# Layer-0 fused edge loop: tensor-engine order of shared PSUM banks, scaled fp16 weight totals with a range check, and zeroing of the totals in the fallback path

A Trainium2 kernel in raw Bass, reviewed for correctness before it was run.

## The reference

~~~python
import numpy as np
import jax
import jax.numpy as jnp
def _softmax(x, axis=-1):
    return jax.nn.softmax(x, axis=axis)
def _gelu(x):
    return jax.nn.gelu(x, approximate=True)
def _silu(x):
    return jax.nn.silu(x)
def _sigmoid(x):
    return jax.nn.sigmoid(x)
def _layernorm(x, axis=-1, eps=1e-05):
    m = jnp.mean(x, axis=axis, keepdims=True)
    v = jnp.var(x, axis=axis, keepdims=True)
    return (x - m) / jnp.sqrt(v + eps)
def _scatter_add(tgt, idx, src, axis=0):
    return tgt.at[idx].add(src)
def _segment_sum(src, seg, n):
    return jax.ops.segment_sum(src, seg, n)
kernel_name = 'mk_gnn_preln_d2_gnn_r8_b5db53'
def setup_inputs(seed: int=0):
    np.random.seed(seed)
    _w = jnp.asarray
    def _rec_inputs():
        import jax
        import jax.numpy as jnp
        _gk = jax.random.key(seed)
        x = -0.0007083 + 1.001 * jax.random.normal(jax.random.fold_in(_gk, 1), (6250, 48), jnp.float32)
        _s = jax.random.randint(jax.random.fold_in(_gk, 2), (100000,), 0, 6250, jnp.int32)
        _d = jax.random.randint(jax.random.fold_in(_gk, 3), (100000,), 0, 6250, jnp.int32)
        _loop = jnp.arange(6250, dtype=jnp.int32)
        src = jnp.concatenate([_s, _d, _loop])
        dst = jnp.concatenate([_d, _s, _loop])
        _o = jnp.argsort(dst, stable=True)
        src = src[_o]
        dst = dst[_o]
        edge_attr_40 = jax.random.uniform(jax.random.fold_in(_gk, 12), (206250, 40), jnp.float32, 0.0, 1)
        edge_weight = jax.random.uniform(jax.random.fold_in(_gk, 14), (206250,), jnp.float32, 0.0, 6.99999)
        node_type_119 = jax.random.randint(jax.random.fold_in(_gk, 15), (6250,), 0, 119, jnp.int32)
        node_vec = jax.random.uniform(jax.random.fold_in(_gk, 16), (6250,), jnp.float32, 0.0, 1.49999)
        return (x, src, dst, edge_attr_40, edge_weight, node_type_119, node_vec)
    x, src, dst, edge_attr_40, edge_weight, node_type_119, node_vec = _rec_inputs()
    def _L0_gnn_setup():
        import jax, jax.numpy as jnp
        import numpy as np
        CUTOFF = 6.0
        LN_EPS = 1e-05
        key = jax.random.key(seed)
        ks = jax.random.split(key, 16)
        N, E, H, R, NEL, G = (6250, 100000, 48, 40, 119, 32)
        inp = {'h': jax.random.normal(ks[0], (N, H), jnp.float32), 'edge_index': jax.random.randint(ks[1], (2, E), 0, N, jnp.int64), 'edge_attr': jax.random.uniform(ks[2], (E, R), jnp.float32), 'distances': jax.random.uniform(ks[3], (E,), jnp.float32) * 7.0, 'atom_z': jax.random.randint(ks[4], (N,), 0, NEL, jnp.int64), 'node_mult': jax.random.uniform(ks[5], (N,), jnp.float32) + 0.5, 'batch': jnp.zeros((N,), jnp.int64), 'W1': jax.random.normal(ks[6], (H, R), jnp.float32) / np.sqrt(R), 'b1': jax.random.normal(ks[7], (H,), jnp.float32) * 0.01, 'W2': jax.random.normal(ks[8], (H, H), jnp.float32) / np.sqrt(H), 'b2': jax.random.normal(ks[9], (H,), jnp.float32) * 0.01, 'emb': jax.random.normal(ks[10], (NEL, G), jnp.float32) * 0.01, 'adaptW': jax.random.normal(ks[11], (G, G), jnp.float32) * 0.01, 'gamma': jnp.ones((H,), jnp.float32), 'beta': jnp.zeros((H,), jnp.float32)}
        return inp
    _L0_gnn_all = _L0_gnn_setup()
    _L0_gnn_in = {k: v for k, v in _L0_gnn_all.items() if k in ('W1', 'b1', 'W2', 'b2', 'emb', 'adaptW', 'gamma', 'beta')}
    del _L0_gnn_all
    def _L1_gnn_setup():
        import jax, jax.numpy as jnp
        import numpy as np
        N = 12500
        E = 200000
        D = 48
        K = 5
        ALPHA = 0.8
        key = jax.random.key(seed)
        k1, k2 = jax.random.split(key)
        x = jax.random.normal(k1, (N, D), dtype=jnp.float32)
        edge_index = jax.random.randint(k2, (2, E), 0, N, dtype=jnp.int32)
        return {'x': x, 'edge_index': edge_index}
    _L1_gnn_all = _L1_gnn_setup()
    _L1_gnn_in = {k: v for k, v in _L1_gnn_all.items() if k in ()}
    del _L1_gnn_all
    return {'x': x, 'src': src, 'dst': dst, 'edge_attr_40': edge_attr_40, 'edge_weight': edge_weight, 'node_type_119': node_type_119, 'node_vec': node_vec, 'L0_gnn_W1': _L0_gnn_in['W1'], 'L0_gnn_b1': _L0_gnn_in['b1'], 'L0_gnn_W2': _L0_gnn_in['W2'], 'L0_gnn_b2': _L0_gnn_in['b2'], 'L0_gnn_emb': _L0_gnn_in['emb'], 'L0_gnn_adaptW': _L0_gnn_in['adaptW'], 'L0_gnn_gamma': _L0_gnn_in['gamma'], 'L0_gnn_beta': _L0_gnn_in['beta']}
def reference(x, src, dst, edge_attr_40, edge_weight, node_type_119, node_vec, L0_gnn_W1, L0_gnn_b1, L0_gnn_W2, L0_gnn_b2, L0_gnn_emb, L0_gnn_adaptW, L0_gnn_gamma, L0_gnn_beta):
    import jax
    import jax.numpy as jnp
    def _L0_gnn_ref(h, edge_index, edge_attr, distances, atom_z, node_mult, batch, W1, b1, W2, b2, emb, adaptW, gamma, beta):
        import jax, jax.numpy as jnp
        import numpy as np
        CUTOFF = 6.0
        LN_EPS = 1e-05
        src, dst = (edge_index[0], edge_index[1])
        N = h.shape[0]
        gate = jax.nn.silu(edge_attr @ W1.T + b1) @ W2.T + b2
        ei = emb[atom_z[src]]
        ej = emb[atom_z[dst]]
        adapt_logit = jnp.sum(ei * (ej @ adaptW.T), axis=-1, keepdims=True)
        gate = gate + adapt_logit
        cw = jnp.where(distances < CUTOFF, 0.5 * (jnp.cos(jnp.pi * distances / CUTOFF) + 1.0), 0.0)
        mj = node_mult[dst]
        msg = gate * h[dst] * (cw * mj)[:, None]
        agg = jax.ops.segment_sum(msg, src, num_segments=N)
        tot = jax.ops.segment_sum(mj, src, num_segments=N)
        agg = agg / jnp.clip(tot, 1e-08, None)[:, None]
        x = h + agg
        mu = jnp.mean(x, axis=-1, keepdims=True)
        var = jnp.mean(jnp.square(x - mu), axis=-1, keepdims=True)
        return (x - mu) / jnp.sqrt(var + LN_EPS) * gamma + beta
    def _L1_gnn_ref(x, edge_index):
        import jax, jax.numpy as jnp
        import numpy as np
        N = 12500
        E = 200000
        D = 48
        K = 5
        ALPHA = 0.8
        n = x.shape[0]
        loops = jnp.arange(n, dtype=edge_index.dtype)
        row = jnp.concatenate([edge_index[0], loops])
        col = jnp.concatenate([edge_index[1], loops])
        deg = jax.ops.segment_sum(jnp.ones(row.shape, x.dtype), col, num_segments=n)
        dinv = jnp.where(deg > 0, jax.lax.rsqrt(deg), jnp.zeros((), x.dtype))
        w = dinv[row] * dinv[col]
        def step(h, _):
            m = jax.ops.segment_sum(w[:, None] * h[row], col, num_segments=n)
            h = (1.0 - ALPHA) * m + ALPHA * x
            return (h, None)
        h, _ = jax.lax.scan(step, x, None, length=K)
        return h
    edge_index = jnp.stack([src, dst])
    batch0 = jnp.zeros((6250,), jnp.int32)
    h = jnp.maximum(_layernorm(x, axis=-1), 0.0)
    x = x + _L0_gnn_ref(h, edge_index, edge_attr_40, edge_weight, node_type_119, node_vec, batch0, L0_gnn_W1, L0_gnn_b1, L0_gnn_W2, L0_gnn_b2, L0_gnn_emb, L0_gnn_adaptW, L0_gnn_gamma, L0_gnn_beta)
    h = jnp.maximum(_layernorm(x, axis=-1), 0.0)
    x = x + _L1_gnn_ref(h, edge_index)
    return x
_drawn_inputs = setup_inputs
def setup_inputs(seed=0):
    import zlib
    import numpy as np
    out = dict(_drawn_inputs(seed))
    spreads = {'L0_gnn_gamma': (1.0, 0.2), 'L0_gnn_beta': (0.0, 0.1)}
    factors = {'edge_attr_40': 5.208,
     'edge_weight': 4.29,
     'node_vec': 6.027,
     'L0_gnn_b1': 183.919,
     'L0_gnn_b2': 64.0,
     'L0_gnn_emb': 64.0,
     'L0_gnn_adaptW': 64.0}
    for name, (base, spread) in spreads.items():
        noise = np.random.default_rng([zlib.crc32(name.encode()), seed]).standard_normal(out[name].shape)
        drawn = base * np.exp(spread * noise) if base else spread * noise
        out[name] = jnp.asarray(drawn.astype(out[name].dtype))
    for name, factor in factors.items():
        out[name] = (out[name] * factor).astype(out[name].dtype)
    return out
~~~

## The kernel before

This version passed the check below.

Parts that the change does not touch are left out, as marked.

~~~python
from contextlib import ExitStack
import concourse.bass as bass
from concourse import mybir
F32, I32, F16 = mybir.dt.float32, mybir.dt.int32, mybir.dt.float16
ALU, ACT, AX = mybir.AluOpType, mybir.ActivationFunctionType, mybir.AxisListType
P = 128
N, H, R, G, T, E = 6250, 48, 40, 32, 119, 206250
TILES = -(-N // P)
NPAD = TILES * P
CHUNKS = 16 * -(-E // (16 * P))
EPAD = CHUNKS * P
QUADS = CHUNKS // 4
BATCH = 8
BATCHES = CHUNKS // BATCH
ROOM = 2 * P
PAIRS = BATCHES // 2
IDS = 3
DUMP = NPAD
ROWS = NPAD + P
W = 64
DW = 96
STEPS = 5
GD = 8
GCOLS = GD * TILES
GROUPS = NPAD // GD
GPB = P // GD
TURN, DEPTH = 2, 4
XP = GPB // TURN // 2
XC = NPAD // XP
FLIPS = -(-TILES // 4)
GT = -(-GROUPS // P)
RE = 32
WROWS = 12
WCH = WROWS * RE // P
ROWS_E = EPAD // RE
EROWS = ROWS_E + 16
EXACT = 15
SCALE = 4096.0
RING = 7
F8, U8 = mybir.dt.float8e4, mybir.dt.uint8
ALPHA = 0.8
CUTOFF = 6.0
EPS = 1e-5
PI = 3.141592653589793
def gnn_kernel(nc, x, src, dst, dist, attr, attr_t, mult_n, types, w1t, b1, w2e, emb, emb_t, adapt_t, gamma, beta,
               edge_rows, dst_first, out):
    ctx = ExitStack()
    with ctx:
        stage = [ctx]
        def sb(name, shape, dt=F32):
            return stage[0].enter_context(nc.sbuf_tensor(name, shape, dt))
        def pb(name, shape):
            return stage[0].enter_context(nc.psum_tensor(name, shape, F32))
        def sem(name):
            return ctx.enter_context(nc.semaphore(name))
        def tiles(ap):
            return ap.rearrange("(t p) c -> p t c", p=P)
        by_dst = nc.dram_tensor("by_dst", [NPAD, DW], F32, kind="Internal")
        by_src = nc.dram_tensor("by_src", [NPAD, G], F32, kind="Internal")
        u_tab = nc.dram_tensor("u_tab", [NPAD, H], F32, kind="Internal")
        sums = [nc.dram_tensor(f"sums{r}", [ROWS, W], F32, kind="Internal") for r in range(4)]
        counts_d = nc.dram_tensor("counts_d", [TILES, P, TILES * P], U8, kind="Internal")
# ... lines 63 to 98 left out
        s_tab = sem("s_tab")
        s_dve = sem("s_dve")
        a_idx, a_seg, a_at, a_h, a_hid, a_gate, a_gath, a_msg, a_sum, a_out, a_dve, a_mg = (
            sem("a_" + n) for n in ("idx", "seg", "at", "h", "hid", "gate", "gath", "msg", "sum", "out", "dve", "mg"))
        b_idx, b_seg, b_eq, b_sum, b_out, b_dve = (
            sem("b_" + n) for n in ("idx", "seg", "eq", "sum", "out", "dve"))
        b_gath = [sem(f"b_gath{p}") for p in range(STEPS + 1)]
        b_add = [sem(f"b_add{p}") for p in range(STEPS + 1)]
        s_add = sem("s_add")
        s_mark = sem("s_mark")
        s_turn = sem("s_turn")
        s_go = sem("s_go")
        s_mark2 = sem("s_mark2")
        s_ones = sem("s_ones")
        s_back = sem("s_back")
        b_back = sem("b_back")
        b_used = sem("b_used")
        b_u = sem("b_u")
        c_load, c_idx, c_win, c_key, c_tr, c_trc, c_dve, c_one, c_cnt, c_took, c_free, c_degc, c_sum = (
            sem("c_" + n) for n in ("load", "idx", "win", "key", "tr", "trc", "dve", "one", "cnt", "took", "free", "degc", "sum"))
        c_stored = [sem(f"c_stored{k}") for k in range(2)]
        c_over, c_over2 = sem("c_over"), sem("c_over2")
        c_turn, c_mark, c_io = sem("c_turn"), sem("c_mark"), sem("c_io")
        d_in = [sem(f"d_in{j}") for j in range(RING)]
        d_lo, d_bank = ([sem(f"d_{n}{k}") for k in range(2)] for n in ("lo", "bank"))
        d_free, d_u, d_turn, d_dve, d_sq, d_ac = (sem("d_" + n) for n in ("free", "u", "turn", "dve", "sq", "ac"))
        s_fin = sem("s_fin")
        s_outd = sem("s_outd")
        r_keep, r_rank, r_io = (sem("r_" + n) for n in ("keep", "rank", "io"))
        p_hot, p_pay, p_tr, p_atc, p_pc = (sem("p_" + n) for n in ("hot", "pay", "tr", "atc", "pc"))
        p_gath = [sem(f"p_gath{b}") for b in range(2)]
        c_flip, c_flipc, c_tot = (sem("c_" + n) for n in ("flip", "flipc", "tot"))
        count = [0]
        variances = [0]
        TURNS = GPB // TURN
        TPP = TURNS // 2
        def at(i, n=1):
            return slice(i, i + n) if isinstance(i, int) else bass.ds(i, n)
        def either(engine, flag, if_so, if_not):
            way = engine.value_load(flag[:], min_val=0, max_val=1)
            with engine.If(way > 0):
# ... lines 140 to 142 left out
        def layernorm(dve, to, tmp, rstd, scale_shift=None):
            V = nc.vector
# ... lines 145 to 165 left out
        def gather_ids(dve, bufs, sums_zeroed_or_added, value, col, by_dst_too, segments, ready):
            gi_s, gi_d, seg = bufs[0:3]
            V = nc.vector
# ... lines 169 to 173 left out
        def merge(dve, bufs, seg_across, n, chain, base, ids_ready, eq_ready):
            _, _, seg, same, before, nbef, away, sidx, ps_seg = bufs
            V = nc.vector
            dve.wait_ge(seg_across, n + 1)
            dve.wait_ge(ids_ready, n + 1)
            V.tensor_tensor(same[:], ps_seg[:], seg[:].unsqueeze(2).to_broadcast([P, 4, P]), ALU.is_equal).then_inc(chain, 1)
            V.tensor_tensor(away[:], dump[:], seg[:], ALU.subtract)
            dve.wait_ge(chain, base + 1)
            V.tensor_tensor(before[:], same[:], tri[:].unsqueeze(1).to_broadcast([P, 4, P]), ALU.mult).then_inc(chain, 1)
            dve.wait_ge(chain, base + 2)
            V.tensor_reduce(nbef[:], before[:], AX.X, ALU.add).then_inc(chain, 1)
            dve.wait_ge(chain, base + 3)
            V.scalar_tensor_tensor(away[:], nbef[:], 0.0, away[:], ALU.is_gt, ALU.mult).then_inc(chain, 1)
            dve.wait_ge(chain, base + 4)
            ins = V.tensor_tensor(sidx, away[:], seg[:], ALU.add)
            if eq_ready is not None:
                ins.then_inc(eq_ready, 1)
        def ids_across(pe, ps_seg, seg, ready, n, done):
            pe.wait_ge(ready, n)
            for c in range(4):
                last = nc.tensor.matmul(ps_seg[:, c, :], seg[:, c:c + 1].to_broadcast([P, P]), ident[:],
                                        start=True, stop=True)
            last.then_inc(done, 1)
        def zero_sums(pool, zero, signal):
            for r in range(4):
                pool.dma_start(sums[r].rearrange("(p t) c -> p (t c)", p=P), zero[:]).then_inc(signal, 16)
        long = ctx.enter_context(ExitStack())
        stage[0] = long
        gstart_f = sb("gstart_f", [P, GT])
        widx = sb("widx", [P, GT, WROWS], I32)
        NW = GT * WROWS * RE
        win = sb("win", [P, GT, WROWS, 2 * RE], I32)
        with ExitStack() as st:
            stage[0] = st
            first_i = sb("first_i", [P, ROWS_E], I32)
            first_f = first_i[:].bitcast(F32)
            junk = sb("junk", [P, ROWS_E], F16)
# ... lines 211 to 215 left out
            mult = sb("mult", [P, TILES, 1])
            zt = sb("zt", [T, NPAD], I32)
            zhot = zt[:].bitcast(F32)
            etab = sb("etab", [T, 2 * G])
# ... lines 220 to 251 left out
            def _(pool):
                pool.iota(gstart[:], [[P * GD, GT]], base=0, channel_multiplier=GD).then_inc(c_io, 1)
                pool.iota(widx[:, 0, :], [[1, WROWS]], base=0, channel_multiplier=0).then_inc(c_io, 1)
                pool.iota(pidx[:], [[0, 1]], base=0, channel_multiplier=1).then_inc(s_const, 1)
                pool.memset(ident[:], 0.0).then_inc(s_const, 1)
# ... lines 257 to 290 left out
            def _(dve):
                V = nc.vector
# ... lines 293 to 295 left out
                link(V.memset(drow[:], 0.0))
                dve.wait_ge(c_io, 2)
                V.tensor_copy(jrow[:], widx[:, 0, :])
                link(V.tensor_copy(gstart_f[:], gstart[:]))
# ... lines 300 to 320 left out
                link(V.tensor_scalar(zhot, zt[:], float(T - 1), None, ALU.min))
                link(V.tensor_scalar(zhot, zhot, pidx_f[0:T, :], None, ALU.is_equal))
                dve.wait_ge(s_e2, 1)
                V.tensor_copy(etab[:, G:2 * G], ps_e[0:T, 0:G]).then_inc(s_e2c, 1)
# ... lines 325 to 332 left out
                V.tensor_copy(drow[:, :, H:H + G], zz[:, :, G:2 * G]).then_inc(s_rows, 1)
                V.memset(tmp[:], 1.0).then_inc(s_rows, 1)
        with ExitStack() as both:
            stage[0] = both
            e_low = sb("e_low", [P, WCH, GT * P])
            e_key = sb("e_key", [P, WCH, GT * P])
            cols = sb("cols", [P, GCOLS], F16)
            place = sb("place", [P, BATCHES, BATCH])
            facts = sb("facts", [P, CHUNKS, 8], F16)
            most = sb("most", [P, 1])
            over = sb("over", [P, TILES, XP])
            over2 = sb("over2", [P, XP])
            minus = sb("minus", [P, 1])
            onesf = sb("onesf", [P, P])
            zero16 = sb("zero16", [P, P], F16)
            ident16 = sb("ident16", [P, P], F16)
            mult_hl = sb("mult_hl", [P, TILES, 2], F16)
            with ExitStack() as st:
                stage[0] = st
                parts = sb("parts", [P, 2 * NW], I32)
                low_i, tile_i = (parts[:, h * NW:(h + 1) * NW].rearrange("p (t j e) -> p t j e", t=GT, j=WROWS) for h in range(2))
                low_f, tile_f = (parts[:, h * NW:(h + 1) * NW].bitcast(F32).rearrange("p (t e) -> p t e", t=GT) for h in range(2))
                key = sb("key", [P, GT, WROWS * RE])
                mult1 = sb("mult1", [P, TILES])
                rel = e_low[:].rearrange("p c g -> p (c g)").rearrange("p (t e) -> p t e", t=GT)
                cols_i = sb("cols_i", [P, GCOLS], I32)
                keep = sb("keep", [P, CHUNKS], F16)
                keep_b = keep[:].rearrange("p (b i) -> p b i", i=BATCH)
                ids_i = sb("ids_i", [P, CHUNKS], I32)
                bits = sb("bits", [P, CHUNKS], I32)
                below = sb("below", [P, P], F16)
                ones16 = sb("ones16", [P, P], F16)
                banks = [pb(f"rank{k}", [P, 512]) for k in range(5)]
                ps_tr = [pb(f"ps_tr{k}", [P, 4, P]) for k in range(2)]
                NTR = GT * WCH * 2
                block = st.enter_context(nc.Block())
                @block.sync
                def _(sp):
                    sp.dma_start(mult1[:], mult_n).then_inc(c_load, 16)
                @block.gpsimd
                def _(pool):
                    pool.iota(cols_i[:], [[1, GCOLS]], base=0, channel_multiplier=0).then_inc(c_io, 1)
                    pool.iota(ids_i[:], [[1, CHUNKS]], base=0, channel_multiplier=0).then_inc(r_io, 1)
                    pool.memset(below[:], 1.0).then_inc(r_io, 1)
# ... lines 377 to 404 left out
                def _(dve):
                    V = nc.vector
                    link = lambda ins: dve_link(dve, ins)
                    V.memset(ones16[:], 1.0)
                    V.memset(minus[:], -float(EXACT))
                    V.memset(onesf[:], 1.0)
                    V.memset(zero16[:], 0.0)
                    V.memset(over[:], 0.0)
                    dve.wait_ge(c_io, 3)
                    V.tensor_copy(cols[:], cols_i[:])
                    V.tensor_copy(ident16[:], ident[:])
                    dve.wait_ge(c_load, 32)
                    link(V.tensor_copy(mult_hl[:, :, 0], mult1[:]))
                    V.tensor_tensor(mult_hl[:, :, 1], mult1[:], mult_hl[:, :, 0], ALU.subtract)
                    V.tensor_scalar(keep[:], cut[:], 0.0, None, ALU.not_equal).then_inc(r_keep, 1)
                    dve.wait_ge(r_io, 3)
                    V.tensor_copy(facts[:, :, 0], ids_i[:])
                    link(V.tensor_copy(facts[:, :, 3], pidx_f[:].to_broadcast([P, CHUNKS])))
                    for k, ids in enumerate((src_f, dst_f)):
                        link(V.tensor_copy(ids_i[:], ids[:]))
                        link(V.tensor_scalar(bits[:], ids_i[:], 7, None, ALU.logical_shift_right))
                        link(V.tensor_copy(facts[:, :, 1 + k], bits[:]))
# ... lines 427 to 431 left out
                    for k in range(BATCH // 2):
                        V.scalar_tensor_tensor(place[:, :, 2 * k:2 * k + 2].rearrange("p b i -> p i b"),
                                               banks[k][:, 0:2 * BATCHES].rearrange("p (i b) -> p i b", i=2), 1.0,
                                               keep_b[:, :, 2 * k:2 * k + 2].rearrange("p b i -> p i b"), ALU.add, ALU.mult)
                    link(V.tensor_reduce(most[:], banks[4][:, 0:BATCHES], AX.X, ALU.max))
                    link(V.tensor_scalar(place[:], place[:], -1.0, None, ALU.add))
                    link(V.tensor_scalar(most[:], most[:], float(ROOM), None, ALU.is_le))
# ... lines 439 to 446 left out
                    link(V.tensor_tensor(rel, rel, gstart_f[:].unsqueeze(2).to_broadcast([P, GT, WROWS * RE]), ALU.subtract))
                    V.scalar_tensor_tensor(key[:], rel, float(TILES), tile_f, ALU.mult, ALU.add).then_inc(c_key, 1)
                    n = 0
                    for k in range(NTR // 3):
# ... lines 451 to 455 left out
                    dve.wait_ge(c_trc, NTR // 3)
            stage[0] = both
            hot_low = sb("hot_low", [P, DEPTH, TURN * WCH, P], F16)
            hot_key = sb("hot_key", [P, DEPTH, TURN * WCH, GCOLS], F16)
            full = sb("full", [P, 2, TILES, P], F8)
            flip = sb("flip", [P, 2, 4 * P], F16)
            deg1 = sb("deg1", [P, FLIPS])
            deg_parts = sb("deg_parts", [P, TILES, FLIPS])
            spare = sb("spare", [P, NPAD], F16)[:]
            check2 = sb("check2", [P, 2])
            ok2 = sb("ok2", [P, 2])
            w1s = sb("w1s", [R, H])
            b1s = sb("b1s", [H, 1])
            w2s = sb("w2s", [H + 1, H])
            attr_sb = sb("attr_sb", [R, 4 * P])
            hid = sb("hid", [H + 1, 4 * P])
            hot = sb("hot", [P, 2 * BATCH, ROOM], F16)
            moved = sb("moved", [P, 4, 8])
            kept_f = sb("kept_f", [P, 4, IDS])
            kept = sb("kept", [P, 2, 4, IDS], I32)
            cut_k = sb("cut_k", [P, 2, 4, 1])
            seg_k = sb("seg_k", [P, 2, 4])
            ag = sb("ag", [P, 2, 4, R])
            dg = sb("dg", [P, 2, 4, DW])
# ... lines 480 to 485 left out
            hmc = sb("hmc", [P, 4, H])
            ad = sb("ad", [P, 4, G])
            ads = sb("ads", [P, 4, 1])
            gate_a = sb("gate_a", [P, 4, H])
            msg = sb("msg", [P, 4, H])
            outrow = sb("outrow", [P, 2, 4, W])
            counts = [pb(f"counts{k}", [P, 512]) for k in range(2 * TURN)]
            ps_tot = pb("ps_tot", [P, 512])[:, 0:2 * TILES]
            ps_flip = pb("ps_flip", [P, 512])
            ps_ok = ps_flip[:, 0:2]
            bank_x, bank_y = pb("bank_x", [P, 512]), pb("bank_y", [P, 512])
            ps_seg = bank_x[:].rearrange("p (c e) -> p c e", c=4)
            ps_gate = bank_x[:, 0:4 * H].rearrange("p (c h) -> p c h", c=4)
            ps_moved = bank_y[:, 0:32].rearrange("p (c k) -> p c k", c=4)
            ps_at = bank_y[:].rearrange("p (c e) -> p c e", c=4)
            ps_h = bank_y
            ps_sum = bank_y[:, 0:4 * H].rearrange("p (c h) -> p c h", c=4)
            def gathered(q, b):
                return q * 96 + (96 if b else 192)
            def over_all(engine, turn, point):
                def block_(b, slot, first):
                    for t in range(TURNS):
                        turn(b, slot, first, t)
                        point(b * 2 + t // TPP, t // TPP, t % TPP, True)
                block_(0, 0, True)
# ... lines 511 to 519 left out
            def _(sp):
# ... lines 521 to 523 left out
                sp.sem_inc(c_free, 1)
                def turn(b, slot, first, t):
                    if t == TURNS - 1:
                        sp.wait_ge(c_took, b * TURNS + TURNS)
# ... lines 528 to 536 left out
            def _(pool):
                def gathers(q, b):
                    pool.wait_ge(a_idx, q + 1)
                    pool.sem_inc(s_mark, 1)
                    for c in range(4):
# ... lines 542 to 544 left out
                def point(q, b, k, more):
                    if k < TPP - 1:
                        return
                    if more:
                        gathers(q + 1, 1 - b)
                    pool.wait_ge(a_out, q + 1)
                    pool.wait_ge(s_add, q * 64 + 64)
                    pool.sem_inc(s_mark, 1)
# ... lines 553 to 559 left out
            def _(act):
                def turn(b, slot, first, t):
                    n = b * TURNS + t
                    if not first and 0 < 2 * t - 1 < FLIPS:
# ... lines 564 to 578 left out
                def take_flip(b, j):
                    n = min(4, TILES - 4 * j) * P
                    act.wait_ge(c_flip, b * FLIPS + (j + 1))
                    nc.scalar.activation(flip[:, j % 2, 0:n], ps_flip[:, 0:n], ACT.Copy, accum_out=deg1[:, j:j + 1]).then_inc(c_flipc, 1)
                    if j == FLIPS - 1:
                        act.wait_ge(c_flipc, b * FLIPS + FLIPS)
# ... lines 585 to 594 left out
                def point(q, b, k, more):
# ... lines 596 to 600 left out
                    if k == 3:
                        act.wait_ge(a_sum, q + 1)
                        nc.scalar.activation(outrow[:, b, :, 0:H], ps_sum, ACT.Copy).then_inc(a_out, 1)
                act.wait_ge(s_load, 16 * (len(loads) + 3))
                over_all(act, turn, point)
# ... lines 606 to 610 left out
            def _(pe):
# ... lines 612 to 616 left out
                def flips(b, slot, j):
# ... lines 618 to 627 left out
                    if j > 0:
                        weigh(b, j - 1)
                def turn(b, slot, first, t):
                    n = b * TURNS + t
                    if not first and 0 < 2 * t - 1 <= FLIPS:
                        flips(b - 1, 1 - slot, 2 * t - 1)
                    pe.wait_ge(c_one, n + 1)
                    if not (first and t < 2):
                        pe.wait_ge(c_took, n - 1)
                    for g in range(TURN):
# ... lines 638 to 640 left out
                    last.then_inc(c_cnt, 1)
                    if not first and 2 * t <= FLIPS:
                        flips(b - 1, 1 - slot, 2 * t)
                def move(q):
                    pe.wait_ge(p_hot, q + 1)
                    for c in range(4):
                        for i in range(BATCH):
                            k = (c // 2) * BATCH + i
                            last = nc.tensor.matmul(ps_moved[:, c, :], hot[:, k, (c % 2) * P:(c % 2 + 1) * P],
                                                    facts[:, at(q * (2 * BATCH) + k), :].rearrange("p a k -> p (a k)"),
                                                    start=(i == 0), stop=(i == BATCH - 1))
                    last.then_inc(p_pay, 1)
                def point(q, b, k, more):
                    if k == 0:
                        if more:
                            move(q + 1)
                        ids_across(pe, ps_seg, seg_k[:, b], a_idx, q + 1, a_seg)
                    if k == 1:
                        if more:
                            pe.wait_ge(p_pc, q * 2 + 3)
                        pe.wait_ge(p_gath[b], gathered(q, b))
                        pe.sem_inc(s_turn, 1)
                        for c in range(4):
                            last = nc.tensor.transpose(ps_at[0:R, c, :], ag[:, b, c, :], ident[:])
                        last.then_inc(p_tr, 1)
                        pe.wait_ge(p_atc, q + 1)
                        pe.sem_inc(s_turn, 1)
                        nc.tensor.matmul(ps_h[0:H, :], w1s[:], attr_sb[:], start=True, stop=True).then_inc(a_h, 1)
                    if k == 2:
                        pe.wait_ge(a_hid, q + 1)
                        pe.wait_ge(a_dve, q * 6 + 1)
                        for c in range(4):
                            last = nc.tensor.matmul(ps_gate[:, c, :], hid[:, c * P:(c + 1) * P], w2s[:], start=True, stop=True)
                        last.then_inc(a_gate, 1)
                    if k == 3:
                        pe.wait_ge(a_msg, q + 1)
                        for c in range(4):
                            last = nc.tensor.matmul(ps_sum[:, c, :], same[:, c, :], msg[:, c, :], start=True, stop=True)
                        last.then_inc(a_sum, 1)
                        pe.wait_ge(a_out, q + 1)
                pe.wait_ge(s_load, 16 * (len(loads) + 3))
                pe.wait_ge(s_ones, 2)
                nc.tensor.matmul(ps_tot, zero16[:], zero16[:, 0:2 * TILES], start=True, stop=False)
                move(0)
                over_all(pe, turn, point)
                for j in range(FLIPS + 1):
                    flips(TILES - 1, 0, j)
                nc.tensor.matmul(ps_tot, zero16[:], zero16[:, 0:2 * TILES], start=False, stop=True).then_inc(c_tot, 1)
                pe.wait_ge(c_dve, 1)
                nc.tensor.matmul(ps_ok, onesf[:], check2[:], start=True, stop=True).then_inc(c_sum, 1)
            @block.vector
            def _(dve):
                V = nc.vector
                link = lambda ins: dve_link(dve, ins)
                flat = place[:].rearrange("p b i -> p (b i)")
                V.memset(outrow[:], 0.0).then_inc(s_ones, 1)
                V.memset(hid[:], 1.0).then_inc(s_ones, 1)
                def turn(b, slot, first, t):
                    n = b * TURNS + t
                    if not (first and t < DEPTH):
# ... lines 701 to 713 left out
                def ids(q, b):
                    dve.wait_ge(p_pay, q + 1)
                    V.tensor_copy(moved[:], ps_moved).then_inc(p_pc, 1)
                    dve.wait_ge(p_pc, q * 2 + 1)
                    V.scalar_tensor_tensor(kept_f[:], moved[:, :, 0:IDS], float(P), moved[:, :, IDS:2 * IDS], ALU.mult, ALU.add).then_inc(p_pc, 1)
                    V.tensor_tensor(cut_k[:, b, :, 0], moved[:, :, 6], moved[:, :, 7], ALU.add)
                    dve.wait_ge(p_pc, q * 2 + 2)
                    V.tensor_copy(seg_k[:, b], kept_f[:, :, 1])
                    V.tensor_copy(kept[:, b], kept_f[:]).then_inc(a_idx, 1)
                def point(q, b, k, more):
                    if k == 0 and more:
                        places(q + 1)
                    if k == 1:
# ... lines 727 to 730 left out
                        merge(dve, (None, None, seg_k[:, b], same, before, nbef, away, sidx[:, b], ps_seg), a_seg, q, a_dve, q * 6,
                              a_idx, None)
                    if k == 2:
                        dve.wait_ge(p_gath[b], gathered(q, b))
                        V.tensor_tensor(hmc[:], dg[:, b, :, 0:H], cut_k[:, b].to_broadcast([P, 4, H]), ALU.mult)
                        V.tensor_tensor(ad[:], sg[:, b], dg[:, b, :, H:H + G], ALU.mult).then_inc(a_dve, 1)
                        dve.wait_ge(a_dve, q * 6 + 5)
                        V.tensor_reduce(ads[:, :, 0], ad[:], AX.X, ALU.add).then_inc(a_dve, 1)
                    if k == 3:
                        dve.wait_ge(a_dve, q * 6 + 6)
                        dve.wait_ge(a_gate, q + 1)
                        V.tensor_tensor(gate_a[:], ps_gate, ads[:].to_broadcast([P, 4, H]), ALU.add).then_inc(a_mg, 1)
                        dve.wait_ge(a_mg, q + 1)
                        V.tensor_tensor(msg[:], gate_a[:], hmc[:], ALU.mult).then_inc(a_msg, 1)
                places(0)
                ids(0, 0)
                over_all(dve, turn, point)
                dve.wait_ge(c_degc, TILES)
                dve.wait_ge(c_over2, TILES)
                link(V.tensor_reduce(deg[:, :, 0], deg_parts[:], AX.X, ALU.add))
                V.tensor_reduce(check2[:, 0:1], deg[:, :, 0], AX.X, ALU.add)
                V.tensor_reduce(check2[:, 1:2], over[:].rearrange("p b k -> p (b k)"), AX.X, ALU.add).then_inc(c_dve, 1)
                dve.wait_ge(c_sum, 1)
                V.tensor_scalar(ok2[:, 0:1], ps_ok[:, 0:1], float(EPAD), None, ALU.is_equal)
                link(V.tensor_scalar(ok2[:, 1:2], ps_ok[:, 1:2], 0.0, None, ALU.is_equal))
                link(V.tensor_tensor(dense_all[:], ok2[:, 0:1], ok2[:, 1:2], ALU.mult))
                link(V.tensor_copy(dense[:], dense_all[0:1, :]))
                dve.wait_ge(c_tot, 1)
                link(V.tensor_reduce(tot[:, :, 0], ps_tot.rearrange("p (t h) -> p t h", h=2), AX.X, ALU.add))
                link(V.tensor_tensor(few_all[:], most[:], dense_all[:], ALU.mult))
                link(V.tensor_copy(few[:], few_all[0:1, :]))
        long.close()
        with ExitStack() as st:
            stage[0] = st
            tmp = sb("tmp0", [P, TILES, H])
            acc = sb("acc", [P, TILES, H])
            part = sb("part", [P, 4, TILES, H + 1])
            rstd = sb("rstd0", [P, TILES, 1])
            zero = sb("zero0", [P, (ROWS // P) * W])
            w1s = sb("w1a", [R, H])
            b1s = sb("b1a", [H, 1])
# ... lines 772 to 778 left out
            sg = sb("sg_a", [P, 4, G])
            same = sb("same_a", [P, 4, P])
            before = sb("before_a", [P, 4, P])
            nbef = sb("nbef_a", [P, 4])
            away = sb("away_a", [P, 4])
            sidx = sb("sidx_a", [P, 4], I32)
            hmc = sb("hmc_a", [P, 4, H])
            ad = sb("ad_a", [P, 4, G])
            ads = sb("ads_a", [P, 4, 1])
            gate_a = sb("gate_a_a", [P, 4, H])
            msg = sb("msg_a", [P, 4, H + 1])
            outrow = sb("outrow_a", [P, 4, W])
            banks = [pb(f"bank{k}", [P, 512]) for k in range(4)]
            ps_seg = banks[0][:].rearrange("p (c e) -> p c e", c=4)
            ps_h = banks[1]
            ps_gate = banks[2][:, 0:4 * H].rearrange("p (c h) -> p c h", c=4)
            ps_sum = banks[3][:, 0:4 * (H + 1)].rearrange("p (c h) -> p c h", c=4)
            block = st.enter_context(nc.Block())
            @block.sync
            def _(sp):
                sp.dma_start(w1s[:], w1t).then_inc(s_load, 16)
                sp.dma_start(b1s[:], b1).then_inc(s_load, 16)
                sp.dma_start(w2s[:], w2e).then_inc(s_load, 16)
                def all_edges():
                    with sp.Fori(0, QUADS) as q:
                        sp.wait_ge(a_idx, q + (PAIRS + 1))
                        sp.dma_start(attr_sb[:], attr_t[:, bass.ds(q * (4 * P), 4 * P)]).then_inc(a_at, 16)
                    sp.wait_ge(s_add, 64 * (QUADS + PAIRS + 2))
                either(sp, few, lambda: sp.wait_ge(s_add, 64 * (PAIRS + 1)), all_edges)
                for r in range(4):
                    sp.dma_start(part[:, r], tiles(sums[r][0:NPAD, 0:H + 1])).then_inc(s_back, 16)
            @block.gpsimd
            def _(pool):
                def all_edges():
                    pool.wait_ge(s_zero, 2)
                    zero_sums(pool, zero, s_add)
                    with pool.Fori(0, QUADS) as q:
                        pool.wait_ge(a_idx, q + (PAIRS + 1))
                        pool.sem_inc(s_mark, 1)
                        for c in range(4):
                            pool.indirect_dma_start(dg[:, c, :], None, by_dst[:, :],
                                                    bass.IndirectOffsetOnAxis(ap=gi_d[:, c:c + 1], axis=0)).then_inc(a_gath, 16)
                            pool.indirect_dma_start(sg[:, c, :], None, by_src[:, :],
                                                    bass.IndirectOffsetOnAxis(ap=gi_s[:, c:c + 1], axis=0)).then_inc(a_gath, 16)
                        pool.wait_ge(a_out, q + (PAIRS + 1))
                        pool.sem_inc(s_mark, 1)
                        for c in range(4):
# ... lines 826 to 829 left out
            def _(act):
                def all_edges():
                    with act.Fori(0, QUADS) as q:
                        act.wait_ge(a_h, q + (PAIRS + 1))
                        nc.scalar.activation(hid[0:H, :], ps_h[0:H, :], ACT.Silu, bias=b1s[:]).then_inc(a_hid, 1)
                        act.wait_ge(a_sum, q + (PAIRS + 1))
                        nc.scalar.activation(outrow[:, :, 0:H + 1], ps_sum[:], ACT.Copy).then_inc(a_out, 1)
                act.wait_ge(s_load, 16 * (len(loads) + 6))
                either(act, few, lambda: act.sem_inc(c_mark, 1), all_edges)
# ... lines 839 to 842 left out
            def _(pe):
                def all_edges():
                    with pe.Fori(0, QUADS) as q:
                        ids_across(pe, ps_seg, seg, a_idx, q + (PAIRS + 1), a_seg)
# ... lines 847 to 858 left out
                pe.wait_ge(s_ones, 4)
                either(pe, few, lambda: pe.sem_inc(c_turn, 1), all_edges)
            @block.vector
            def _(dve):
                V = nc.vector
                link = lambda ins: dve_link(dve, ins)
                V.memset(zero[:], 0.0).then_inc(s_zero, 1)
                V.memset(outrow[:], 0.0).then_inc(s_ones, 1)
                V.memset(hid[:], 1.0).then_inc(s_ones, 1)
                def all_edges():
                    bufs = (gi_s, gi_d, seg, same, before, nbef, away, sidx[:], ps_seg)
                    with dve.Fori(0, QUADS) as q:
                        col = dve.snap(q * 4)
                        gather_ids(dve, bufs, s_add, q * 64 + 64 * (PAIRS + 2), col, True, src_f, a_idx)
                        merge(dve, bufs, a_seg, q + PAIRS, a_dve, q * 6 + 6 * PAIRS, a_idx, None)
                        dve.wait_ge(a_gath, q * 128 + 128)
                        V.tensor_tensor(hmc[:], dg[:, :, 0:H], cut[:, bass.ds(col, 4)].unsqueeze(2).to_broadcast([P, 4, H]), ALU.mult)
                        V.tensor_copy(msg[:, :, H:H + 1], dg[:, :, H + G:H + G + 1])
                        V.tensor_tensor(ad[:], sg[:], dg[:, :, H:H + G], ALU.mult).then_inc(a_dve, 1)
                        dve.wait_ge(a_dve, q * 6 + (6 * PAIRS + 5))
                        V.tensor_reduce(ads[:, :, 0], ad[:], AX.X, ALU.add).then_inc(a_dve, 1)
                        dve.wait_ge(a_dve, q * 6 + (6 * PAIRS + 6))
                        dve.wait_ge(a_gate, q + (PAIRS + 1))
                        V.tensor_tensor(gate_a[:], ps_gate[:], ads[:].to_broadcast([P, 4, H]), ALU.add).then_inc(a_mg, 1)
                        dve.wait_ge(a_mg, q + (PAIRS + 1))
                        V.tensor_tensor(msg[:, :, 0:H], gate_a[:], hmc[:], ALU.mult).then_inc(a_msg, 1)
                either(dve, few, lambda: dve.sem_inc(s_mark2, 1), all_edges)
                dve.wait_ge(s_back, 64)
                link(V.tensor_tensor(part[:, 0], part[:, 0], part[:, 1], ALU.add))
                link(V.tensor_tensor(part[:, 2], part[:, 2], part[:, 3], ALU.add))
                link(V.tensor_tensor(part[:, 0], part[:, 0], part[:, 2], ALU.add))
                link(V.tensor_scalar(tot[:], tot[:], few_all[:], None, ALU.mult))
                link(V.tensor_tensor(tot[:], tot[:], part[:, 0, :, H:H + 1], ALU.add))
                link(V.tensor_scalar(row[:], tot[:], 1e-8, None, ALU.max))
                link(V.reciprocal(row2[:], row[:]))
                link(V.tensor_tensor(tmp[:], part[:, 0, :, 0:H], row2[:].to_broadcast([P, TILES, H]), ALU.mult))
                link(V.tensor_tensor(tmp[:], tmp[:], hs_n[:], ALU.add))
                layernorm(dve, acc[:], tmp, rstd, (gam, bet))
                link(V.tensor_tensor(xs[:], xs[:], acc[:], ALU.add))
                link(V.tensor_copy(tmp[:], xs[:]))
                layernorm(dve, hs_n[:], tmp, rstd)
        with ExitStack() as st:
            stage[0] = st
            x0s = sb("x0s1", [P, TILES, H])
            acc = sb("acc1", [P, TILES, H])
# ... lines 904 to 923 left out
            ROUNDS = TILES // RING
            PARTS = ((0, 4), (4, 3))
            block = st.enter_context(nc.Block())
            @block.sync
            def _(sp):
# ... lines 929 to 940 left out
                def over_edges():
                    for p in range(L1PASSES):
                        sp.wait_ge(b_add[p], 64 * (QUADS + 1))
                        for r in range(4):
                            sp.dma_start(part[:, r], tiles(sums[r][0:NPAD, 0:H])).then_inc(b_back, 16)
                        sp.wait_ge(b_used, p + 1)
                        sp.dma_start(tiles(u_tab[:, :]), acc[:]).then_inc(b_u, 16)
# ... lines 948 to 1019 left out
            def _(dve):
                V = nc.vector
# ... lines 1022 to 1096 left out
def kernel(x, src, dst, edge_attr_40, edge_weight, node_type_119, node_vec, L0_gnn_W1, L0_gnn_b1, L0_gnn_W2,
# ... lines 1098 to 1132 left out
    args = [nc.dram_tensor(f"in_{n}", a.shape, mybir.dt.from_np(a.dtype), kind="ExternalInput").ap() for n, a in arrays.items()]
    out = nc.dram_tensor("out_0", (NPAD, H), F32, kind="ExternalOutput").ap()
# ... lines 1135 to 1138 left out
~~~

## The change

The change lets the tensor engine run further ahead in the fused layer-0 loop. The id broadcast comes before the next pair's move, the gate matmul joins step `k == 1`, and the wait for the output copy shifts from the end of a pair to the start of the next. It scales the node multiplicities by 1024 before their fp16 high/low split and divides the totals by the same factor. A new check, `in_range`, sends inputs above 60 to the all-edges path, which now clears `tot` itself in place of a multiply by `few_all`.

~~~diff
--- before.py
+++ after.py
@@ -35,8 +35,10 @@
 ROWS_E = EPAD // RE
 EROWS = ROWS_E + 16
 EXACT = 15
 SCALE = 4096.0
+MULT_SCALE = 1024.0
+MULT_MAX = 60.0
 RING = 7
 F8, U8 = mybir.dt.float8e4, mybir.dt.uint8
 ALPHA = 0.8
 CUTOFF = 6.0
@@ -104,12 +106,10 @@
             sem("b_" + n) for n in ("idx", "seg", "eq", "sum", "out", "dve"))
         b_gath = [sem(f"b_gath{p}") for p in range(STEPS + 1)]
         b_add = [sem(f"b_add{p}") for p in range(STEPS + 1)]
         s_add = sem("s_add")
-        s_mark = sem("s_mark")
-        s_turn = sem("s_turn")
-        s_go = sem("s_go")
-        s_mark2 = sem("s_mark2")
+        s_mark, s_turn, s_go = (sem("s_" + n) for n in ("mark", "turn", "go"))
+        s_tot = sem("s_tot")
         s_ones = sem("s_ones")
         s_back = sem("s_back")
         b_back = sem("b_back")
         b_used = sem("b_used")
@@ -117,9 +117,10 @@
         c_load, c_idx, c_win, c_key, c_tr, c_trc, c_dve, c_one, c_cnt, c_took, c_free, c_degc, c_sum = (
             sem("c_" + n) for n in ("load", "idx", "win", "key", "tr", "trc", "dve", "one", "cnt", "took", "free", "degc", "sum"))
         c_stored = [sem(f"c_stored{k}") for k in range(2)]
         c_over, c_over2 = sem("c_over"), sem("c_over2")
-        c_turn, c_mark, c_io = sem("c_turn"), sem("c_mark"), sem("c_io")
+        c_turn, c_mark = sem("c_turn"), sem("c_mark")
+        c_io = sem("c_io")
         d_in = [sem(f"d_in{j}") for j in range(RING)]
         d_lo, d_bank = ([sem(f"d_{n}{k}") for k in range(2)] for n in ("lo", "bank"))
         d_free, d_u, d_turn, d_dve, d_sq, d_ac = (sem("d_" + n) for n in ("free", "u", "turn", "dve", "sq", "ac"))
         s_fin = sem("s_fin")
@@ -196,10 +197,10 @@
             last.then_inc(done, 1)
         def zero_sums(pool, zero, signal):
             for r in range(4):
                 pool.dma_start(sums[r].rearrange("(p t) c -> p (t c)", p=P), zero[:]).then_inc(signal, 16)
-        long = ctx.enter_context(ExitStack())
-        stage[0] = long
+        windows = ctx.enter_context(ExitStack())
+        stage[0] = windows
         gstart_f = sb("gstart_f", [P, GT])
         widx = sb("widx", [P, GT, WROWS], I32)
         NW = GT * WROWS * RE
         win = sb("win", [P, GT, WROWS, 2 * RE], I32)
@@ -338,8 +339,9 @@
             e_key = sb("e_key", [P, WCH, GT * P])
             cols = sb("cols", [P, GCOLS], F16)
             place = sb("place", [P, BATCHES, BATCH])
             facts = sb("facts", [P, CHUNKS, 8], F16)
+            in_range = sb("in_range", [P, 1])
             most = sb("most", [P, 1])
             over = sb("over", [P, TILES, XP])
             over2 = sb("over2", [P, XP])
             minus = sb("minus", [P, 1])
@@ -353,8 +355,9 @@
                 low_i, tile_i = (parts[:, h * NW:(h + 1) * NW].rearrange("p (t j e) -> p t j e", t=GT, j=WROWS) for h in range(2))
                 low_f, tile_f = (parts[:, h * NW:(h + 1) * NW].bitcast(F32).rearrange("p (t e) -> p t e", t=GT) for h in range(2))
                 key = sb("key", [P, GT, WROWS * RE])
                 mult1 = sb("mult1", [P, TILES])
+                square = sb("square", [P, TILES])
                 rel = e_low[:].rearrange("p c g -> p (c g)").rearrange("p (t e) -> p t e", t=GT)
                 cols_i = sb("cols_i", [P, GCOLS], I32)
                 keep = sb("keep", [P, CHUNKS], F16)
                 keep_b = keep[:].rearrange("p (b i) -> p b i", i=BATCH)
@@ -413,8 +416,12 @@
                     dve.wait_ge(c_io, 3)
                     V.tensor_copy(cols[:], cols_i[:])
                     V.tensor_copy(ident16[:], ident[:])
                     dve.wait_ge(c_load, 32)
+                    link(V.tensor_tensor(square[:], mult1[:], mult1[:], ALU.mult))
+                    link(V.tensor_scalar(square[:], square[:], MULT_MAX ** 2, None, ALU.is_le))
+                    link(V.tensor_reduce(in_range[:], square[:], AX.X, ALU.add))
+                    link(V.tensor_scalar(mult1[:], mult1[:], MULT_SCALE, None, ALU.mult))
                     link(V.tensor_copy(mult_hl[:, :, 0], mult1[:]))
                     V.tensor_tensor(mult_hl[:, :, 1], mult1[:], mult_hl[:, :, 0], ALU.subtract)
                     V.tensor_scalar(keep[:], cut[:], 0.0, None, ALU.not_equal).then_inc(r_keep, 1)
                     dve.wait_ge(r_io, 3)
@@ -461,10 +468,10 @@
             flip = sb("flip", [P, 2, 4 * P], F16)
             deg1 = sb("deg1", [P, FLIPS])
             deg_parts = sb("deg_parts", [P, TILES, FLIPS])
             spare = sb("spare", [P, NPAD], F16)[:]
-            check2 = sb("check2", [P, 2])
-            ok2 = sb("ok2", [P, 2])
+            check2 = sb("check2", [P, 3])
+            ok2 = sb("ok2", [P, 3])
             w1s = sb("w1s", [R, H])
             b1s = sb("b1s", [H, 1])
             w2s = sb("w2s", [H + 1, H])
             attr_sb = sb("attr_sb", [R, 4 * P])
@@ -491,9 +498,9 @@
             outrow = sb("outrow", [P, 2, 4, W])
             counts = [pb(f"counts{k}", [P, 512]) for k in range(2 * TURN)]
             ps_tot = pb("ps_tot", [P, 512])[:, 0:2 * TILES]
             ps_flip = pb("ps_flip", [P, 512])
-            ps_ok = ps_flip[:, 0:2]
+            ps_ok = ps_flip[:, 0:3]
             bank_x, bank_y = pb("bank_x", [P, 512]), pb("bank_y", [P, 512])
             ps_seg = bank_x[:].rearrange("p (c e) -> p c e", c=4)
             ps_gate = bank_x[:, 0:4 * H].rearrange("p (c h) -> p c h", c=4)
             ps_moved = bank_y[:, 0:32].rearrange("p (c k) -> p c k", c=4)
@@ -651,11 +658,13 @@
                                                     start=(i == 0), stop=(i == BATCH - 1))
                     last.then_inc(p_pay, 1)
                 def point(q, b, k, more):
                     if k == 0:
+                        if not (isinstance(q, int) and q == 0):
+                            pe.wait_ge(a_out, q)
+                        ids_across(pe, ps_seg, seg_k[:, b], a_idx, q + 1, a_seg)
                         if more:
                             move(q + 1)
-                        ids_across(pe, ps_seg, seg_k[:, b], a_idx, q + 1, a_seg)
                     if k == 1:
                         if more:
                             pe.wait_ge(p_pc, q * 2 + 3)
                         pe.wait_ge(p_gath[b], gathered(q, b))
@@ -665,9 +674,8 @@
                         last.then_inc(p_tr, 1)
                         pe.wait_ge(p_atc, q + 1)
                         pe.sem_inc(s_turn, 1)
                         nc.tensor.matmul(ps_h[0:H, :], w1s[:], attr_sb[:], start=True, stop=True).then_inc(a_h, 1)
-                    if k == 2:
                         pe.wait_ge(a_hid, q + 1)
                         pe.wait_ge(a_dve, q * 6 + 1)
                         for c in range(4):
                             last = nc.tensor.matmul(ps_gate[:, c, :], hid[:, c * P:(c + 1) * P], w2s[:], start=True, stop=True)
@@ -676,9 +684,8 @@
                         pe.wait_ge(a_msg, q + 1)
                         for c in range(4):
                             last = nc.tensor.matmul(ps_sum[:, c, :], same[:, c, :], msg[:, c, :], start=True, stop=True)
                         last.then_inc(a_sum, 1)
-                        pe.wait_ge(a_out, q + 1)
                 pe.wait_ge(s_load, 16 * (len(loads) + 3))
                 pe.wait_ge(s_ones, 2)
                 nc.tensor.matmul(ps_tot, zero16[:], zero16[:, 0:2 * TILES], start=True, stop=False)
                 move(0)
@@ -747,20 +754,24 @@
                 over_all(dve, turn, point)
                 dve.wait_ge(c_degc, TILES)
                 dve.wait_ge(c_over2, TILES)
                 link(V.tensor_reduce(deg[:, :, 0], deg_parts[:], AX.X, ALU.add))
+                V.tensor_copy(check2[:, 2:3], in_range[:])
                 V.tensor_reduce(check2[:, 0:1], deg[:, :, 0], AX.X, ALU.add)
                 V.tensor_reduce(check2[:, 1:2], over[:].rearrange("p b k -> p (b k)"), AX.X, ALU.add).then_inc(c_dve, 1)
                 dve.wait_ge(c_sum, 1)
                 V.tensor_scalar(ok2[:, 0:1], ps_ok[:, 0:1], float(EPAD), None, ALU.is_equal)
                 link(V.tensor_scalar(ok2[:, 1:2], ps_ok[:, 1:2], 0.0, None, ALU.is_equal))
+                link(V.tensor_scalar(ok2[:, 2:3], ps_ok[:, 2:3], float(NPAD), None, ALU.is_equal))
                 link(V.tensor_tensor(dense_all[:], ok2[:, 0:1], ok2[:, 1:2], ALU.mult))
                 link(V.tensor_copy(dense[:], dense_all[0:1, :]))
                 dve.wait_ge(c_tot, 1)
                 link(V.tensor_reduce(tot[:, :, 0], ps_tot.rearrange("p (t h) -> p t h", h=2), AX.X, ALU.add))
+                link(V.tensor_scalar(tot[:], tot[:], 1.0 / MULT_SCALE, None, ALU.mult))
                 link(V.tensor_tensor(few_all[:], most[:], dense_all[:], ALU.mult))
+                link(V.tensor_tensor(few_all[:], few_all[:], ok2[:, 2:3], ALU.mult))
                 link(V.tensor_copy(few[:], few_all[0:1, :]))
-        long.close()
+        windows.close()
         with ExitStack() as st:
             stage[0] = st
             tmp = sb("tmp0", [P, TILES, H])
             acc = sb("acc", [P, TILES, H])
@@ -784,9 +795,9 @@
             sidx = sb("sidx_a", [P, 4], I32)
             hmc = sb("hmc_a", [P, 4, H])
             ad = sb("ad_a", [P, 4, G])
             ads = sb("ads_a", [P, 4, 1])
-            gate_a = sb("gate_a_a", [P, 4, H])
+            gate_a = sb("gate_all", [P, 4, H])
             msg = sb("msg_a", [P, 4, H + 1])
             outrow = sb("outrow_a", [P, 4, W])
             banks = [pb(f"bank{k}", [P, 512]) for k in range(4)]
             ps_seg = banks[0][:].rearrange("p (c e) -> p c e", c=4)
@@ -865,8 +876,9 @@
                 V.memset(zero[:], 0.0).then_inc(s_zero, 1)
                 V.memset(outrow[:], 0.0).then_inc(s_ones, 1)
                 V.memset(hid[:], 1.0).then_inc(s_ones, 1)
                 def all_edges():
+                    V.memset(tot[:], 0.0).then_inc(s_tot, 1)
                     bufs = (gi_s, gi_d, seg, same, before, nbef, away, sidx[:], ps_seg)
                     with dve.Fori(0, QUADS) as q:
                         col = dve.snap(q * 4)
                         gather_ids(dve, bufs, s_add, q * 64 + 64 * (PAIRS + 2), col, True, src_f, a_idx)
@@ -881,14 +893,14 @@
                         dve.wait_ge(a_gate, q + (PAIRS + 1))
                         V.tensor_tensor(gate_a[:], ps_gate[:], ads[:].to_broadcast([P, 4, H]), ALU.add).then_inc(a_mg, 1)
                         dve.wait_ge(a_mg, q + (PAIRS + 1))
                         V.tensor_tensor(msg[:, :, 0:H], gate_a[:], hmc[:], ALU.mult).then_inc(a_msg, 1)
-                either(dve, few, lambda: dve.sem_inc(s_mark2, 1), all_edges)
+                either(dve, few, lambda: dve.sem_inc(s_tot, 1), all_edges)
                 dve.wait_ge(s_back, 64)
                 link(V.tensor_tensor(part[:, 0], part[:, 0], part[:, 1], ALU.add))
                 link(V.tensor_tensor(part[:, 2], part[:, 2], part[:, 3], ALU.add))
                 link(V.tensor_tensor(part[:, 0], part[:, 0], part[:, 2], ALU.add))
-                link(V.tensor_scalar(tot[:], tot[:], few_all[:], None, ALU.mult))
+                dve.wait_ge(s_tot, 1)
                 link(V.tensor_tensor(tot[:], tot[:], part[:, 0, :, H:H + 1], ALU.add))
                 link(V.tensor_scalar(row[:], tot[:], 1e-8, None, ALU.max))
                 link(V.reciprocal(row2[:], row[:]))
                 link(V.tensor_tensor(tmp[:], part[:, 0, :, 0:H], row2[:].to_broadcast([P, TILES, H]), ALU.mult))
~~~

## The check

The check is the build for the chip, then a run in the instruction-level simulator with its race detector on. The run must end, and the outputs must be finite and agree with the reference within bounds. The ways it can end:

A. it passes
B. a data race: two accesses to the same memory (SBUF, PSUM or DRAM) that nothing orders, a PSUM bank conflict among them
C. a semaphore race: a wait that different increments can meet, or an increment or clear that is not ordered with a wait and can change what the wait sees
D. deadlock or hang: instructions wait on each other for ever, whether the build finds the cycle, the simulator stops, or the run times out
E. NaN or inf turns up in an output or on the way
F. wrong values: finite, but they differ from the reference by more than the check allows
G. a read of memory that was never written or still holds another tile's data, or an access out of bounds
H. the build refuses the kernel: no space, an operand or instruction that the hardware rules do not allow, or a check of the builder such as low-precision accumulation
I. the chip stops the program with an error

## The review, before the run

Real sizes: `TILES` = 49, `NPAD` = 6272, `CHUNKS` = 1616, `PAIRS` = 101, `TURNS` = 8, `TPP` = 4, `FLIPS` = 13.

**bank_y (`ps_moved`, `ps_at`, `ps_h`, `ps_sum`).** The wait on `a_out` that ended `k == 3` is gone.
- The next PE write to this bank is `move(q + 1)` at the following `k == 0`, or `ps_at` at `k == 1` in the last pair. Both come after `pe.wait_ge(a_out, q)`.
- ACT raises `a_out` once per pair, so value q means `ps_sum` of pair q-1 has been read. Only q = 0 skips the wait, and nothing precedes it there.
- `move(1)` also follows the `a_idx` wait of `ids_across(0)`, so `ps_moved` of pair 0 has been read.
- `p_pc >= 2q+3` is the first increment of `ids(q+1)`, so `ps_at` follows the read of `ps_moved`. `p_atc` then guards `ps_h`, and `a_hid` guards `ps_sum`.

**bank_x (`ps_seg`, `ps_gate`).** The gate matmul now runs in `k == 1` with its waits unchanged.
- `a_dve >= 6q+1` is the increment on `same`, the only reader of `ps_seg`. DVE adds six per pair (four in `merge`, two at `k == 2`), so the value is exact.
- `ids_across(q)` overwrites `ps_gate(q-1)`. PE waited for `a_msg >= q` at the previous `k == 3`, which follows DVE's read into `gate_a`.

**Deadlock, the least trusted place.** PE now blocks at `k == 1` on `a_hid` and `a_dve`, before its next `turn`.
- DVE issues `merge` in its own `k == 1`, needing `p_pay` and `a_seg`, which PE raised at `k == 0`. Before the change PE already waited on DVE's `ids(q+1)` in this step.
- ACT must issue the Silu before its next `turn`, because that turn would need PE's next counts. ACT's lines 596 to 600 are hidden.
- Five lines exactly fit one `if k == 1:` with wait `p_tr`, copy, wait `a_h`, Silu. Splitting them into `k == 1` and `k == 2` would need six.
- The attribute copy must already sit in `k == 1`, since PE waited for `p_atc` there. This closes the suspicion by inference rather than by a visible line.
- `move(q+1)` after `ids_across(q)` adds no cycle: `a_idx >= q+1` comes from `ids(q)`, one pair earlier.

**SBUF reuse.** The next Silu into `hid` waits for `a_h`, behind the gate matmuls in PE order. `same` is rewritten after `a_seg(q+1)`, behind `ps_sum(q)`. `msg` is rewritten after `a_gate(q+1)`, also behind it.

**Scaling.** The multiplicity is at most 1.5 × 6.027 ≈ 9.04, or about 9257 after scaling. The guard's limit is 60 × 1024 = 61440, below fp16's 65504. The low part is at most 4, so the split error is about 1e-3 before dividing by 1024. Totals stay in fp32 PSUM, and 1/1024 is exact.

**Range check.** Each partition counts 49, and the ones matmul gives 6272 = `NPAD`, exact in fp32, provided the hidden padding of `mult_n` is small. The copy into `check2[:, 2:3]` precedes the reduction that carries `c_dve`, like its unsignalled neighbour. A three-column output is plain; the fallback already uses 49 columns.

**`tot` and `s_tot`.** Exactly one branch runs and either raises `s_tot` by one before `dve.wait_ge(s_tot, 1)`. On the few path, `few_all` is 1, so dropping the multiply changes nothing; column H of `outrow` stays zero, so the later addition changes nothing either. The fallback clears `tot` before adding.

**Build.** The semaphore count is unchanged (`s_mark2` out, `s_tot` in). New SBUF is about 200 bytes in a nested stage that closes early, and 12 bytes of data in the large stage, which is near 202 KB by estimate. Residual risks are a hidden use of `s_mark2` or `long`, or a repeated tensor name.

Chances: A 0.86, B 0.03, C 0.02, D 0.04, E 0.005, F 0.02, G 0.005, H 0.015, I 0.005.

Forecast: A

## The result

The version passed the check.

## Which parts matter

Each of these was run through the same check:

- the change without its part at lines 655 to 680 (from `if more:`) of the kernel before: passed the check

## Why

**Output read against the next writer of bank_y.** The old `pe.wait_ge(a_out, q + 1)` at the end of `k == 3` kept PE off `bank_y` until ACT had copied `ps_sum`. The new `pe.wait_ge(a_out, q)` stands at the top of `k == 0`, ahead of `move(q + 1)`. PE's writes to `bank_y` after `ps_sum` all come later in its stream.
- With `move(q + 1)` above that wait, `ps_moved` could be written while ACT still reads `ps_sum`, because no wait shown ties `p_hot` to that value of `a_out` (the body of `places` is left out).
- With `q + 1` instead of `q`, PE would wait at `k == 0` for a value that needs `a_sum`. PE raises that later in the same stream, at `k == 3`, so the result would be a deadlock.

Neither slip was run.

**Gate matmul in bank_x.** `ps_gate` shares the bank with `ps_seg`. `pe.wait_ge(a_dve, q * 6 + 1)` moved with the matmul. DVE raises `a_dve` six times per pair and the first is on `same`, the only reader of `ps_seg`. In the other direction, `ids_across` of the next pair follows `pe.wait_ge(a_msg, q + 1)`, which comes after DVE has read `ps_gate` into `gate_a`.

**Progress.** PE now waits for `a_hid` at `k == 1`, before its next `turn`. The run ended, so ACT and DVE reach their part without needing that turn. ACT's lines 596 to 600 are left out, so their layout is inferred.

**Weight totals.** `mult1` is multiplied by `MULT_SCALE` before the fp16 split, and `tot` by `1.0 / MULT_SCALE` after the reduction. The inputs stay below about 9.04, or 9257 scaled, inside fp16. Without the second multiply the divisor on the few path would be 1024 times too large, giving wrong values there (not run); the fallback clears `tot`.

**Range flag.** 128 partitions of 49 ones sum to 6272, exact in fp32 and equal to `float(NPAD)`. The flag's copy into `check2` precedes the reduction that carries `c_dve`, as the unsignalled first column already did.

**Clearing `tot`.** One branch runs, and either raises `s_tot` once before `dve.wait_ge(s_tot, 1)`. The memset also suits the new guard. An input of about 64 or more exceeds fp16's 65504 once scaled; if the conversion then gives infinity, `tot` is infinite or NaN, and multiplying that by a zero `few_all` gives NaN. The memset discards it.

**What the runs decide.** The full change passes. The change with PE's part at lines 655 to 680 left as before also passes. The scaling, range check and `tot` handling therefore pass the check under either PE order, and the new PE order is not needed to pass. No run splits the PE part into its own pieces.

**What stays open.** No output shown says which branch of `few` ran. If both branches are correct, a pass looks the same either way, so the memset path or the scaled totals may not have decided the output. An input above 60 was not run. The 49 tiles give 98 of the 101 pairs; the other 3 must come from lines left out.

## On a chip

A simulator pass leaves open whether the unsignalled copy into `check2[:, 2:3]` has landed when a later Vector instruction raises `c_dve`; the Trainium skill's VectorE page says that the drain between two Vector instructions is not a data-visibility fence, and it does not treat this cross-engine case. It also leaves open any gain in speed from the new PE order. No chip run is shown.

## The review in hindsight

The forecast of A was right. The deciding step was to list the tenants of `bank_y` and see that PE's next writes to it come after `pe.wait_ge(a_out, q)`, together with the `a_dve` count of six per pair for `bank_x`. The chance of a deadlock rested on hidden ACT lines. The review said that it closed this by inference, and the finished run agrees.

Two points were thin. On `tot` the review said that dropping the multiply changes nothing on the few path and that the fallback clears `tot` first. It did not say why a memset is better than a multiply by zero: past the range limit `tot` may be infinite or NaN, and zero times that is NaN. It also did not say that a pass cannot tell which branch of `few` ran.

It did not count the pairs outside the printed turns either: 49 tiles give 98, and `PAIRS` is 101. The rest lie in left-out lines.

## What to carry to other kernels

When a wait moves from the end of one trip to the start of the next, list every tenant of the bank it guarded and check that the next writer stands below the wait in the same engine's stream. Check also what orders the last trip's read before any later use of the bank, since no next trip follows it. Then check the wait's number: the value must come from the trip before, not from work that the waiter itself has still to issue. When a guard sends out-of-range data to a fallback, clear the discarded buffer instead of multiplying it by zero. A pass on one input does not show which branch ran.
